# Rebalancing the final row scaling of the first layer's node table between ScalarE and VectorE, with its stores and the tail order of both engines

A Trainium2 kernel in raw Bass, reviewed for correctness before it was run.

## The reference

~~~python
import numpy as np
import jax
import jax.numpy as jnp
def _softmax(x, axis=-1):
    return jax.nn.softmax(x, axis=axis)
def _gelu(x):
    return jax.nn.gelu(x, approximate=True)
def _silu(x):
    return jax.nn.silu(x)
def _sigmoid(x):
    return jax.nn.sigmoid(x)
def _layernorm(x, axis=-1, eps=1e-05):
    m = jnp.mean(x, axis=axis, keepdims=True)
    v = jnp.var(x, axis=axis, keepdims=True)
    return (x - m) / jnp.sqrt(v + eps)
def _scatter_add(tgt, idx, src, axis=0):
    return tgt.at[idx].add(src)
def _segment_sum(src, seg, n):
    return jax.ops.segment_sum(src, seg, n)
kernel_name = 'mk_gps_d1_gnn_r8_fda3bc'
def setup_inputs(seed: int=0):
    np.random.seed(seed)
    _w = jnp.asarray
    def _rec_inputs():
        import jax
        import jax.numpy as jnp
        _gk = jax.random.key(seed)
        x = -0.000124 + 1 * jax.random.normal(jax.random.fold_in(_gk, 1), (6250, 256), jnp.float32)
        src = jax.random.randint(jax.random.fold_in(_gk, 2), (200000,), 0, 6250, jnp.int32)
        dst = jax.random.randint(jax.random.fold_in(_gk, 3), (200000,), 0, 6250, jnp.int32)
        _o = jnp.argsort(dst, stable=True)
        src = src[_o]
        dst = dst[_o]
        edge_weight = jax.random.uniform(jax.random.fold_in(_gk, 12), (200000,), jnp.float32, 0.0, 0.999999)
        return (x, src, dst, edge_weight)
    x, src, dst, edge_weight = _rec_inputs()
    def _L0_gnn_setup():
        import jax, jax.numpy as jnp
        import numpy as np
        N_NODES = 18870
        N_EDGES = 150000
        DIM = 256
        EPS = 1e-05
        def _layer_norm(x, g, b):
            mu = jnp.mean(x, axis=-1, keepdims=True)
            var = jnp.mean(jnp.square(x - mu), axis=-1, keepdims=True)
            return (x - mu) * jax.lax.rsqrt(var + EPS) * g + b
        def _gcn_conv(x, edge_index, edge_weight, W, b):
            n = x.shape[0]
            row, col = (edge_index[0], edge_index[1])
            loop = jnp.arange(n, dtype=row.dtype)
            row = jnp.concatenate([row, loop])
            col = jnp.concatenate([col, loop])
            ew = jnp.concatenate([edge_weight, jnp.ones((n,), dtype=x.dtype)])
            deg = jax.ops.segment_sum(ew, col, num_segments=n)
            dis = jnp.where(deg > 0, jax.lax.rsqrt(jnp.where(deg > 0, deg, 1.0)), 0.0)
            norm = dis[row] * ew * dis[col]
            h = x @ W.T
            msg = h[row] * norm[:, None]
            out = jax.ops.segment_sum(msg, col, num_segments=n)
            return out + b
        def _block(x, edge_index, edge_weight, g, bln, W, b):
            h = _layer_norm(x, g, bln)
            h = _gcn_conv(h, edge_index, edge_weight, W, b)
            h = jax.nn.relu(h)
            return x + h
        key = jax.random.key(seed)
        ks = jax.random.split(key, 8)
        s = 0.05
        return {'x': jax.random.normal(ks[0], (N_NODES, DIM), dtype=jnp.float32), 'edge_index': jax.random.randint(ks[1], (2, N_EDGES), 0, N_NODES, dtype=jnp.int64) if jax.config.jax_enable_x64 else jax.random.randint(ks[1], (2, N_EDGES), 0, N_NODES).astype(jnp.int32), 'edge_weight': jax.random.uniform(ks[2], (N_EDGES,), dtype=jnp.float32), 'ln6_g': jnp.ones((DIM,), jnp.float32), 'ln6_b': jnp.zeros((DIM,), jnp.float32), 'W6': jax.random.normal(ks[3], (DIM, DIM), jnp.float32) * s, 'b6': jnp.zeros((DIM,), jnp.float32), 'ln7_g': jnp.ones((DIM,), jnp.float32), 'ln7_b': jnp.zeros((DIM,), jnp.float32), 'W7': jax.random.normal(ks[4], (DIM, DIM), jnp.float32) * s, 'b7': jnp.zeros((DIM,), jnp.float32), 'Wp': jax.random.normal(ks[5], (DIM, DIM), jnp.float32) * s, 'bp': jnp.zeros((DIM,), jnp.float32)}
    _L0_gnn_all = _L0_gnn_setup()
    _L0_gnn_in = {k: v for k, v in _L0_gnn_all.items() if k in ('ln6_g', 'ln6_b', 'W6', 'b6', 'ln7_g', 'ln7_b', 'W7', 'b7', 'Wp', 'bp')}
    del _L0_gnn_all
    def _L0_mix_setup():
        import jax, jax.numpy as jnp
        import numpy as np
        NHEAD = 8
        ATT_EPS = 1e-06
        LN_EPS = 1e-05
        def _layernorm(x, g, b):
            mu = jnp.mean(x, axis=-1, keepdims=True)
            var = jnp.mean(jnp.square(x - mu), axis=-1, keepdims=True)
            return (x - mu) * jax.lax.rsqrt(var + LN_EPS) * g + b
        key = jax.random.key(seed)
        ks = jax.random.split(key, 7)
        N, L, C = (4, 2048, 256)
        s = 1.0 / np.sqrt(C)
        return {'x': jax.random.normal(ks[0], (N, L, C), jnp.float32), 'Wq': jax.random.normal(ks[1], (C, C), jnp.float32) * s, 'Wk': jax.random.normal(ks[2], (C, C), jnp.float32) * s, 'Wv': jax.random.normal(ks[3], (C, C), jnp.float32) * s, 'Wm': jax.random.normal(ks[4], (C, C), jnp.float32) * s, 'W1': jax.random.normal(ks[5], (2 * C, 2 * C), jnp.float32) * (1.0 / np.sqrt(2 * C)), 'W2': jax.random.normal(ks[6], (2 * C, C), jnp.float32) * (1.0 / np.sqrt(2 * C)), 'g1': jnp.ones((C,), jnp.float32), 'b1': jnp.zeros((C,), jnp.float32), 'g2': jnp.ones((C,), jnp.float32), 'b2': jnp.zeros((C,), jnp.float32)}
    _L0_mix_all = _L0_mix_setup()
    _L0_mix_in = {k: v for k, v in _L0_mix_all.items() if k in ('Wq', 'Wk', 'Wv', 'Wm', 'W1', 'W2', 'g1', 'b1', 'g2', 'b2')}
    del _L0_mix_all
    def _L0_ffn_setup():
        import jax, jax.numpy as jnp
        import numpy as np
        B, S, D, E, H, K = (4, 512, 256, 8, 512, 2)
        key = jax.random.key(seed)
        ks = jax.random.split(key, 6)
        x = jax.random.normal(ks[0], (B, S, D), jnp.float32)
        Wg = jax.random.normal(ks[1], (D, E), jnp.float32) * 0.02
        bg = jnp.zeros((E,), jnp.float32)
        W1 = jax.random.normal(ks[2], (E, D, H), jnp.float32) * 0.02
        b1 = jnp.zeros((E, H), jnp.float32)
        W2 = jax.random.normal(ks[3], (E, H, D), jnp.float32) * 0.02
        b2 = jnp.zeros((E, D), jnp.float32)
        return {'x': x, 'Wg': Wg, 'bg': bg, 'W1': W1, 'b1': b1, 'W2': W2, 'b2': b2}
    _L0_ffn_all = _L0_ffn_setup()
    _L0_ffn_in = {k: v for k, v in _L0_ffn_all.items() if k in ('Wg', 'bg', 'W1', 'b1', 'W2', 'b2')}
    del _L0_ffn_all
    return {'x': x, 'src': src, 'dst': dst, 'edge_weight': edge_weight, 'L0_gnn_ln6_g': _L0_gnn_in['ln6_g'], 'L0_gnn_ln6_b': _L0_gnn_in['ln6_b'], 'L0_gnn_W6': _L0_gnn_in['W6'], 'L0_gnn_b6': _L0_gnn_in['b6'], 'L0_gnn_ln7_g': _L0_gnn_in['ln7_g'], 'L0_gnn_ln7_b': _L0_gnn_in['ln7_b'], 'L0_gnn_W7': _L0_gnn_in['W7'], 'L0_gnn_b7': _L0_gnn_in['b7'], 'L0_gnn_Wp': _L0_gnn_in['Wp'], 'L0_gnn_bp': _L0_gnn_in['bp'], 'L0_mix_Wq': _L0_mix_in['Wq'], 'L0_mix_Wk': _L0_mix_in['Wk'], 'L0_mix_Wv': _L0_mix_in['Wv'], 'L0_mix_Wm': _L0_mix_in['Wm'], 'L0_mix_W1': _L0_mix_in['W1'], 'L0_mix_W2': _L0_mix_in['W2'], 'L0_mix_g1': _L0_mix_in['g1'], 'L0_mix_b1': _L0_mix_in['b1'], 'L0_mix_g2': _L0_mix_in['g2'], 'L0_mix_b2': _L0_mix_in['b2'], 'L0_ffn_Wg': _L0_ffn_in['Wg'], 'L0_ffn_bg': _L0_ffn_in['bg'], 'L0_ffn_W1': _L0_ffn_in['W1'], 'L0_ffn_b1': _L0_ffn_in['b1'], 'L0_ffn_W2': _L0_ffn_in['W2'], 'L0_ffn_b2': _L0_ffn_in['b2']}
def reference(x, src, dst, edge_weight, L0_gnn_ln6_g, L0_gnn_ln6_b, L0_gnn_W6, L0_gnn_b6, L0_gnn_ln7_g, L0_gnn_ln7_b, L0_gnn_W7, L0_gnn_b7, L0_gnn_Wp, L0_gnn_bp, L0_mix_Wq, L0_mix_Wk, L0_mix_Wv, L0_mix_Wm, L0_mix_W1, L0_mix_W2, L0_mix_g1, L0_mix_b1, L0_mix_g2, L0_mix_b2, L0_ffn_Wg, L0_ffn_bg, L0_ffn_W1, L0_ffn_b1, L0_ffn_W2, L0_ffn_b2):
    import jax
    import jax.numpy as jnp
    def _L0_gnn_ref(x, edge_index, edge_weight, ln6_g, ln6_b, W6, b6, ln7_g, ln7_b, W7, b7, Wp, bp):
        import jax, jax.numpy as jnp
        import numpy as np
        N_NODES = 18870
        N_EDGES = 150000
        DIM = 256
        EPS = 1e-05
        def _layer_norm(x, g, b):
            mu = jnp.mean(x, axis=-1, keepdims=True)
            var = jnp.mean(jnp.square(x - mu), axis=-1, keepdims=True)
            return (x - mu) * jax.lax.rsqrt(var + EPS) * g + b
        def _gcn_conv(x, edge_index, edge_weight, W, b):
            n = x.shape[0]
            row, col = (edge_index[0], edge_index[1])
            loop = jnp.arange(n, dtype=row.dtype)
            row = jnp.concatenate([row, loop])
            col = jnp.concatenate([col, loop])
            ew = jnp.concatenate([edge_weight, jnp.ones((n,), dtype=x.dtype)])
            deg = jax.ops.segment_sum(ew, col, num_segments=n)
            dis = jnp.where(deg > 0, jax.lax.rsqrt(jnp.where(deg > 0, deg, 1.0)), 0.0)
            norm = dis[row] * ew * dis[col]
            h = x @ W.T
            msg = h[row] * norm[:, None]
            out = jax.ops.segment_sum(msg, col, num_segments=n)
            return out + b
        def _block(x, edge_index, edge_weight, g, bln, W, b):
            h = _layer_norm(x, g, bln)
            h = _gcn_conv(h, edge_index, edge_weight, W, b)
            h = jax.nn.relu(h)
            return x + h
        x = _block(x, edge_index, edge_weight, ln6_g, ln6_b, W6, b6)
        x = _block(x, edge_index, edge_weight, ln7_g, ln7_b, W7, b7)
        return x @ Wp.T + bp
    def _L0_mix_ref(x, Wq, Wk, Wv, Wm, W1, W2, g1, b1, g2, b2):
        import jax, jax.numpy as jnp
        import numpy as np
        NHEAD = 8
        ATT_EPS = 1e-06
        LN_EPS = 1e-05
        def _layernorm(x, g, b):
            mu = jnp.mean(x, axis=-1, keepdims=True)
            var = jnp.mean(jnp.square(x - mu), axis=-1, keepdims=True)
            return (x - mu) * jax.lax.rsqrt(var + LN_EPS) * g + b
        N, L, C = x.shape
        H = NHEAD
        D = C // H
        q = (x @ Wq).reshape(N, L, H, D)
        k = (x @ Wk).reshape(N, L, H, D)
        v = (x @ Wv).reshape(N, L, H, D)
        Q = jax.nn.elu(q) + 1.0
        K = jax.nn.elu(k) + 1.0
        v = v / L
        KV = jnp.einsum('nshd,nshv->nhdv', K, v)
        Z = 1.0 / (jnp.einsum('nlhd,nhd->nlh', Q, K.sum(axis=1)) + ATT_EPS)
        msg = jnp.einsum('nlhd,nhdv,nlh->nlhv', Q, KV, Z) * L
        msg = msg.reshape(N, L, C) @ Wm
        msg = _layernorm(msg, g1, b1)
        h = jnp.concatenate([x, msg], axis=-1) @ W1
        h = jax.nn.relu(h) @ W2
        msg = _layernorm(h, g2, b2)
        return x + msg
    def _L0_ffn_ref(x, Wg, bg, W1, b1, W2, b2):
        import jax, jax.numpy as jnp
        import numpy as np
        B, S, D, E, H, K = (4, 512, 256, 8, 512, 2)
        Bv, Sv, Dv = x.shape
        gate_scores = x @ Wg + bg
        _, idx = jax.lax.top_k(gate_scores, K)
        mask = jax.nn.one_hot(idx, E, dtype=x.dtype).sum(axis=-2)
        xf = x.reshape(-1, Dv)
        mf = mask.reshape(-1, E)
        h = jax.nn.gelu(jnp.einsum('td,edh->teh', xf, W1) + b1[None], approximate=False)
        y = jnp.einsum('teh,ehd->ted', h, W2) + b2[None]
        out = jnp.einsum('ted,te->td', y, mf)
        return out.reshape(Bv, Sv, Dv)
    edge_index = jnp.stack([src, dst])
    xn = _layernorm(x, axis=-1)
    x = x + _L0_gnn_ref(xn, edge_index, edge_weight, L0_gnn_ln6_g, L0_gnn_ln6_b, L0_gnn_W6, L0_gnn_b6, L0_gnn_ln7_g, L0_gnn_ln7_b, L0_gnn_W7, L0_gnn_b7, L0_gnn_Wp, L0_gnn_bp) + _L0_mix_ref(xn[None], L0_mix_Wq, L0_mix_Wk, L0_mix_Wv, L0_mix_Wm, L0_mix_W1, L0_mix_W2, L0_mix_g1, L0_mix_b1, L0_mix_g2, L0_mix_b2)[0]
    x = x + _L0_ffn_ref(_layernorm(x, axis=-1)[None], L0_ffn_Wg, L0_ffn_bg, L0_ffn_W1, L0_ffn_b1, L0_ffn_W2, L0_ffn_b2)[0]
    return x
_drawn_inputs = setup_inputs
def setup_inputs(seed=0):
    import zlib
    import numpy as np
    out = dict(_drawn_inputs(seed))
    spreads = {'L0_gnn_ln6_g': (1.0, 0.6),
     'L0_gnn_ln6_b': (0.0, 0.32),
     'L0_gnn_b6': (0.0, 0.314),
     'L0_gnn_ln7_g': (1.0, 0.6),
     'L0_gnn_ln7_b': (0.0, 0.38),
     'L0_gnn_b7': (0.0, 0.321),
     'L0_gnn_bp': (0.0, 0.1),
     'L0_mix_g1': (1.0, 0.2),
     'L0_mix_b1': (0.0, 0.1),
     'L0_mix_g2': (1.0, 0.2),
     'L0_mix_b2': (0.0, 0.1),
     'L0_ffn_bg': (0.0, 0.1),
     'L0_ffn_b1': (0.0, 0.548),
     'L0_ffn_b2': (0.0, 0.1)}
    factors = {}
    for name, (base, spread) in spreads.items():
        noise = np.random.default_rng([zlib.crc32(name.encode()), seed]).standard_normal(out[name].shape)
        drawn = base * np.exp(spread * noise) if base else spread * noise
        out[name] = jnp.asarray(drawn.astype(out[name].dtype))
    for name, factor in factors.items():
        out[name] = (out[name] * factor).astype(out[name].dtype)
    return out
~~~

## The kernel before

This version passed the check below.

Parts that the change does not touch are left out, as marked.

~~~python
from contextlib import ExitStack
import numpy as np
import concourse.bass as bass
from concourse import mybir
ALU = mybir.AluOpType
ACT = mybir.ActivationFunctionType
AX = mybir.AxisListType
F32 = mybir.dt.float32
I32 = mybir.dt.int32
BF16 = mybir.dt.bfloat16
F16 = mybir.dt.float16
P = 128
N_NODES, N_EDGES, D = 6250, 200000, 256
KB = D // P
W = -(-N_NODES // P)
NCH = -(-N_EDGES // P)
U = 4
PIECES = 8
STATIC = U * PIECES
OWN = STATIC - 1
SLOTS = OWN
S_SLOTS = 16
EARLY = (8, 16)
LO_MIN = 1
DEG = OWN + 5
PACK = 4
FRONT = 8
NCOL = -(-(NCH + 1) // 8) * 8
NO_EDGES = NCH
RB = -(-NCH // P)
REST_FROM = NCOL + FRONT
DCOL = NCOL + FRONT
EDGE_LINKS = 6
HEADS, HD = 8, 32
HPB = P // HD
NE, HID = 8, 512
HBLK = HID // P
EW_COLS = NE * (KB * HID + HBLK * D)
EW_STEP = -(-EW_COLS // W // 8) * 8
Z_UP, W_UP, H_UP = 1024.0, 1024.0, 256.0
HALVES = ((0, 0), (0, 1), (1, 0))
EPS = 1e-5
ATT_EPS = 1e-6
Q, QN = 4, P // 4
PARTS = 3
XG = 7
X_FIRST = 3
CUTS = (0, 4 * XG, 6 * XG, W)
H_DVE = CUTS[2]
RSQRT_BITS = 0x5F3759DF
NEWTON = 3
LN_LINKS = 5 + 3 * NEWTON
L1_LINKS = 2 * LN_LINKS + 6
FIRST_LOADS = 4
WEIGHT_LOADS = 16
LATE = NE // 2
N_CONSTS = 25
TURN = 6
ROOT_LINKS = 6 + 3 * NEWTON
assert (W - 1) % TURN == 0 and TURN % 2 == 0 and W % XG == 0 and Q * W <= 256 and DEG % PACK == 0 and PACK * QN == P
class Chain:
    def __init__(self, eng, sem, before, per, turn):
        self.eng, self.sem, self.before, self.per, self.turn, self.n = eng, sem, before, per, turn, 0
    def link(self, ins):
        self.n += 1
        ins.then_inc(self.sem, 1)
        self.eng.wait_ge(self.sem, self.turn * self.per + (self.before + self.n))
def gps_kernel(nc, x, src_cols, dst_cols, ew_cols, dst_rows, vecs, W6T, W7T, WpT, Wq, Wk, Wv, Wm, W1, W2,
               ln_cols, mix_cols, Wg, bg, eW, eb1, eb2, out):
    with ExitStack() as ctx:
        def sb(name, shape, dt=F32):
            return ctx.enter_context(nc.sbuf_tensor(name, shape, dt))
        sems = {}
        class Sems:
            def __getitem__(self, name):
                if name not in sems:
                    sems[name] = ctx.enter_context(nc.semaphore(name))
                return sems[name]
        s = Sems()
        dve_, act_, pe_, pool_, sp_ = nc.vector, nc.scalar, nc.tensor, nc.gpsimd, nc.sync
        xn_d = nc.dram_tensor("xn_d", [(W + 1) * P, D], F32).ap()
        h1_d = nc.dram_tensor("h1_d", [(W + 2) * P, D], F32).ap()
        h2_d = nc.dram_tensor("h2_d", [(W + 2) * P, D], F32).ap()
        x1_d = nc.dram_tensor("x1_d", [(W + 1) * P, D], F32).ap()
        r_d = nc.dram_tensor("r_d", [(W + 1) * P, D], F32).ap()
# ... lines 86 to 122 left out
        w_s1 = sb("w_s1", [P, W]); w_s2 = sb("w_s2", [P, W]); w_s3 = sb("w_s3", [P, W])
        dis = sb("dis", [P, W + 1])
        idx_all = sb("idx_all", [P, W, OWN], I32); idx_r = sb("idx_r", [P, 1], I32)
        gs = sb("gs", [P, SLOTS, D]); gr = sb("gr", [P, D])
# ... lines 127 to 143 left out
        bank = [ctx.enter_context(nc.psum_tensor(f"bank{i}", [P, 512], F32)) for i in range(8)]
# ... lines 145 to 157 left out
        dst_i = dst_f[:, :].bitcast(I32)
        xh = experts[:, 0:W * D].rearrange("p (t d) -> p t d", t=W)
        class Carve:
            def __init__(self, flat, at, end):
                self.flat, self.at, self.end = flat, at, end
            def take(self, n, dt=F32):
                words = n if dt == F32 else -(-n // 2)
                piece = self.flat[:, self.at:self.at + words]
                self.at += words
                assert self.at <= self.end
                return piece if dt == F32 else piece.bitcast(dt)
        ffn_room = Carve(w1[:, :, :].rearrange("p k n -> p (k n)"), 0, 2 * KB * HID)
        hT = [hT0]
# ... lines 171 to 202 left out
        def expert_of(w, k):
            return (w, k + LATE) if k < NE - LATE else (w + 1, k - (NE - LATE))
        (T_LO, T_SHARED, T_REST, T_OFF, T_OFF2, T_N, T_BASE, T_BASE2, T_DREST, T_DOFF, T_DN, T_DBASE) = range(12)
        TABLES = 12
# ... lines 207 to 221 left out
        def _(sp):
            sp.dma_start(drow_i, dst_rows).then_inc(s["rows_in"], 16)
            for dst_t, src_t in ((dst_i, dst_cols), (ew[:, :], ew_cols), (src_row[:, :], src_cols)):
                sp.dma_start(dst_t, src_t).then_inc(s["edges_in"], 16)
            for i in range(0, W, XG):
                sp.dma_start(xh[:, i:i + XG, :],
                             x[i * P:(i + XG) * P, :].rearrange("(t p) d -> p t d", p=P)
                             ).then_inc(s["x_first" if i < X_FIRST * XG else "x_in"], 16)
            n = 0
            for t, a in ((w6, W6T), (w7, W7T), (wk, Wk)):
                sp.dma_start(t[:, :, :], a.rearrange("(k p) n -> p k n", p=P)).then_inc(s["weights_first"], 16)
            with nc.allow_non_contiguous_dma(reason="a few columns"):
                sp.dma_start(lncol[:, :, :], ln_cols).then_inc(s["weights_first"], 16)
            for t, a in ((wp, WpT), (wq, Wq), (wv, Wv), (wm, Wm), (w1, W1), (w2, W2)):
                sp.dma_start(t[:, :, :], a.rearrange("(k p) n -> p k n", p=P)).then_inc(s["weights_in"], 16)
                n += 1
            for i in range(5):
                sp.dma_start(vec[:, i, :], vecs[i:i + 1, :].to_broadcast([P, D])).then_inc(s["weights_in"], 16)
                n += 1
            with nc.allow_non_contiguous_dma(reason="a few columns"):
                sp.dma_start(mixcol[:, :, :], mix_cols).then_inc(s["weights_in"], 16)
                sp.dma_start(wg[:, :, :], Wg.rearrange("(k p) n -> p k n", p=P)).then_inc(s["weights_in"], 16)
                sp.dma_start(bgr[:, :], bg.to_broadcast([P, NE])).then_inc(s["weights_in"], 16)
                sp.dma_start(eb1c[:, :, :], eb1).then_inc(s["weights_in"], 16)
                sp.dma_start(eb2r[:, :], eb2).then_inc(s["weights_in"], 16)
                n += 5
            assert n == WEIGHT_LOADS
            sp.wait_ge(s["consts"], N_CONSTS)
            for table, b in ((xn_d, W), (h1_d, 0), (h1_d, W + 1), (h2_d, W + 1), (x1_d, W), (r_d, 0)):
                sp.dma_start(rows(table, b), zero_tile[:, :]).then_inc(s["blank_out"], 16)
            def tile(t, b):
                r0 = sp.snap(t * P) if not isinstance(t, int) else t * P
                sp.wait_ge(s["xn_done"], t + 1)
                sp.dma_start(xn_d[bass.ds(r0, P), :], t_b[b][:, :]).then_inc(s[f"xn_out{b}"], 16)
            def h1_rows(g):
                sp.dma_start(h1_d[(g * XG + 1) * P:((g + 1) * XG + 1) * P, :].rearrange("(t p) d -> p t d", p=P),
                             xh[:, g * XG:(g + 1) * XG, :]).then_inc(s["h1_out"], 16)
            tile(0, 0)
            with sp.Fori(0, CUTS[2] // 2) as p:
                tile(2 * p + 1, 1)
                tile(2 * p + 2, 0)
            for g in range(2):
                sp.wait_ge(s["h_act"], (g + 1) * XG)
                h1_rows(g)
            with sp.Fori(CUTS[2] // 2, (W - 1) // 2) as p:
                tile(2 * p + 1, 1)
                tile(2 * p + 2, 0)
            for g in range(2, H_DVE // XG):
                sp.wait_ge(s["h_act"], (g + 1) * XG)
                h1_rows(g)
            for t, n in ((H_DVE, 4), (H_DVE + 4, XG - 4)):
                sp.wait_ge(s["h_dve"], t + n - H_DVE)
                sp.dma_start(h1_d[(t + 1) * P:(t + n + 1) * P, :].rearrange("(t p) d -> p t d", p=P),
                             xh[:, t:t + n, :]).then_inc(s["h1_out"], 16)
            sp.wait_ge(s["blank_out"], 16 * 6)
            sp.wait_ge(s["kv_acc"], W)
            sp.wait_ge(s["h1_out"], 16 * (W // XG + 1))
            for b in range(2):
                sp.wait_ge(s[f"xn_out{b}"], 16 * ((W + 1 - b) // 2))
            sp.sem_inc(s["table1"], 1)
            sp.dma_start(hself[:, :], rows(h1_d, 1)).then_inc(s["self_in"], 16)
            sp.dma_start(u1[:, :], rows(xn_d, 0)).then_inc(s["xn_in"], 16)
            def window1(w, last=False):
                here, after, after2, piece = w * P, (w + 1) * P, (w + 2) * P, w * EW_STEP
                if not last:
                    here, after, after2, piece = sp.snap(here), sp.snap(after), sp.snap(after2), sp.snap(piece)
                sp.wait_ge(s["ew_low"], w)
                sp.dma_start(ew_in[:, :], eW[:, bass.ds(piece, EW_STEP)]).then_inc(s["experts_in"], 16)
                sp.wait_ge(s["self_used"], w + 1)
                sp.dma_start(hself[:, :], h1_d[bass.ds(after2, P), :]).then_inc(s["self_in"], 16)
                sp.wait_ge(s["r_done"], w)
                sp.dma_start(u2[:, :], x[bass.ds(here, P), :]).then_inc(s["x_again"], 16)
                sp.wait_ge(s["xn1_tp"], w + 1)
                sp.wait_ge(s["xn_kept"], w + 1)
                sp.dma_start(u1[:, :], xn_d[bass.ds(after, P), :]).then_inc(s["xn_in"], 16)
                sp.wait_ge(s["h2_done"], w + 1)
                sp.dma_start(h2_d[bass.ds(here, P), :], u4[:, :]).then_inc(s["h2_out"], 16)
                sp.wait_ge(s["x1_done"], w + 1)
                sp.dma_start(x1_d[bass.ds(here, P), :], u5[:, :]).then_inc(s["x1_out"], 16)
                if last:
                    sp.wait_ge(s["h2_done"], W + 1)
                    sp.dma_start(rows(h2_d, W), u4[:, :]).then_inc(s["h2_out"], 16)
                if last:
                    sp.wait_ge(s["h2_out"], 16 * (W + 1))
                    sp.sem_inc(s["table2"], 1)
                sp.wait_ge(s["r_done"], w + 1)
                sp.dma_start(r_d[bass.ds(after, P), :], u6[:, :]).then_inc(s["r_out"], 16)
            with sp.Fori(0, W - 1) as w:
                window1(w)
            window1(W - 1, last=True)
# ... lines 312 to 321 left out
            def r_tile(w):
                sp.wait_ge(s["x3_done"], w)
                sp.dma_start(u2[:, :], rows(r_d, w)).then_inc(s["r_in"], 16)
            with sp.Fori(0, W) as w:
                here, nxt, nxt2 = sp.snap(w * P), sp.snap((w + 1) * P), sp.snap((w + 2) * P)
                sp.wait_ge(s["x3_done"], w)
# ... lines 328 to 341 left out
        def _(pool):
# ... lines 343 to 364 left out
            const(pool.memset(fold, 0.0))
            const(pool.memset(dis[:, 0:1], 0.0))
            const(pool.iota(win_first[:, 0:W], [[P, W]], channel_multiplier=0, allow_small_or_imprecise_dtypes=True))
            const(pool.iota(chunk_id[:, :], [[P, RB]], channel_multiplier=1, allow_small_or_imprecise_dtypes=True))
# ... lines 369 to 395 left out
            def degrees_rest(t):
                lo = own_column(pool, t)
                after, off = degree_columns(pool, t)
                with pool.Fori(after - 1, lo + (OWN - DEG + FRONT), 1) as c:
                    pool.wait_ge(s["deg_rest_set"], c + off + 1)
                    pool.tensor_tensor(own_r, dst_all[:, bass.ds(c, 1)], win_first[:, bass.ds(t, 1)],
# ... lines 402 to 408 left out
            degrees_rest(0)
            with pool.Fori(0, (W - 1) // 2) as p:
                degrees_rest(2 * p + 1)
                degrees_rest(2 * p + 2)
            def gathers(layer, table):
# ... lines 414 to 427 left out
                def rest(n_rest, base):
                    with pool.Fori(0, n_rest, 1) as i:
                        pool.wait_ge(s["idx_rest_set"], base + i + 1)
                        pool.sem_inc(s["gate"], 1)
# ... lines 432 to 444 left out
        def _(act):
            act.wait_ge(s["consts"], N_CONSTS)
            def xn_tile(t, b, p):
                act.wait_ge(s[f"xn_out{b}"], 16 * p)
                if not isinstance(t, int):
                    act.wait_ge(s["kv_acc"], t - 1)
                act.activation(t_b[b][:, :], xh[:, bass.ds(t, 1), :], ACT.Identity, scale=rstd_all[:, bass.ds(t, 1)],
                               bias=shift_all[:, bass.ds(t, 1)]).then_inc(s["xn_done"], 1)
            def turned(t):
# ... lines 454 to 456 left out
            def key_exp(t):
# ... lines 458 to 461 left out
                act.activation(u3[:, :], u2[:, :], ACT.Exp, scale=-1.0).then_inc(s["k_exp"], 1)
            def scaled(t):
                act.activation(xh[:, bass.ds(t, 1), :], xh[:, bass.ds(t, 1), :], ACT.Copy,
                               scale=dis[:, bass.ds(t + 1, 1)]).then_inc(s["h_act"], 1)
            def degrees_out(i):
                act.wait_ge(s["deg_fold"], i + 1)
                act.copy(deg_w[:, CUTS[i]:CUTS[i + 1]], bank[2][:, 0:CUTS[i + 1] - CUTS[i]]).then_inc(s["deg_out"], 1)
            def pair(p, scale=None, out=None, part=1):
                for b in (0, 1):
                    t = 2 * p + b
                    key_exp(t)
                    if scale is not None:
                        act.wait_ge(s["dis_set"], part)
                        scaled(scale + 2 * b)
                    turned(t + 1)
                    if b == 0 and out is not None:
                        degrees_out(out)
                    if not isinstance(t, int):
                        xn_tile(t + 2, b, p + 1)
                    elif t + 2 < W:
                        act.wait_ge(s["kv_acc"], t + 1)
                        xn_tile(t + 2, b, p + 1)
                    if scale is not None:
                        scaled(scale + 2 * b + 1)
            act.wait_ge(s["shift_ps"], 2)
            act.copy(hb[:, 0, :], bank[1][0:1, 0:D])
            act.copy(hb[:, 1, :], bank[2][0:1, 0:D])
            for k in range(KB):
                act.activation(w6[:, k, :], w6[:, k, :], ACT.Copy, scale=lncol[:, 0, k:k + 1])
                a = act.activation(w7[:, k, :], w7[:, k, :], ACT.Copy, scale=lncol[:, 2, k:k + 1])
            a.then_inc(s["weights_set"], 1)
            act.wait_ge(s["shift_ps"], 3)
            act.copy(u8[:, :], wide(2)).then_inc(s["weights_set"], 1)
            act.wait_ge(s["stats_set"], 1)
            xn_tile(0, 0, 0)
            xn_tile(1, 1, 0)
            act.wait_ge(s["shift_ps"], 4)
            act.copy(w1bias[:, :], bank[3][:, 0:HBLK])
            turned(0)
            for k in range(KB):
                a = act.activation(w1[:, KB + k, :], w1[:, KB + k, :], ACT.Copy, scale=mixcol[:, 0, k:k + 1])
            a.then_inc(s["weights_set"], 1)
            first, second = CUTS[1] // 2, CUTS[2] // 2
            with act.Fori(0, first) as p:
                pair(p)
            pair(first, out=0)
            pair(first + 1)
            with act.Fori(first + 2, second) as p:
                pair(p, scale=4 * p - 4 * (first + 2))
            n = 4 * (second - first - 2)
            pair(second, scale=n, out=1)
            pair(second + 1, scale=n + 4)
            assert n + 8 == CUTS[1]
            pair(second + 2, scale=n + 8, part=2)
            degrees_out(2)
            key_exp(W - 1)
            with act.Fori(n + 12, H_DVE) as t:
                scaled(t)
            act.wait_ge(s["kv_acc"], W)
            act.copy(u6[:, :], wide(6)).then_inc(s["kxT_set"], 1)
            def next_h(w):
                act.wait_ge(s["z1_tp"], w + 1)
                act.wait_ge(s["h7_ps"], w)
                act.copy(zT[:, :, :], half(1)).then_inc(s["z1T_set"], 1)
            def next_h_scaled(w):
                act.wait_ge(s["h7_ps"], w + 1)
                act.wait_ge(s["h2_out"], 16 * w)
                act.activation(u4[:, :], wide(7), ACT.Copy, scale=dis[:, bass.ds(w, 1)]).then_inc(s["h2_done"], 1)
            with act.Fori(0, W) as w:
                act.wait_ge(s["xn1_tp"], w + 1)
                act.wait_ge(s["hh_ps"], w)
                act.copy(xT[:, :, :], half(5)).then_inc(s["xn1T_set"], 1)
                act.wait_ge(s["q_min"], w + 1)
                act.activation(t_a[1][:, :], t_a[0][:, :], ACT.Exp).then_inc(s["q_exp"], 1)
                act.wait_ge(s["x1_done"], w)
                act.copy(xn_keep[:, :], u1[:, :]).then_inc(s["xn_kept"], 1)
                act.wait_ge(s["experts_in"], 16 * (w + 1))
                act.activation(ew_part[0][:, bass.ds(w * EW_STEP, EW_STEP)], ew_in[:, :], ACT.Copy,
                               scale=W_UP).then_inc(s["ew_high"], 1)
                next_h(w)
                act.wait_ge(s["msg_tp"], w + 1)
                act.wait_ge(s["m_ps"], w)
                act.copy(mT[:, :, :], half(5)).then_inc(s["msgT_set"], 1)
                next_h_scaled(w)
                act.wait_ge(s["mn_tp"], w + 1)
                act.copy(nT[:, :, :], half(5)).then_inc(s["mnT_set"], 1)
                act.wait_ge(s["hh_ps"], w + 1)
                act.wait_ge(s["y1_ps"], w)
                for j in range(HBLK):
                    act.activation(hT[0][:, j, :], bank[6][:, j * P:(j + 1) * P], ACT.Relu,
                                   bias=w1bias[:, j:j + 1]).then_inc(s["hr_done"], 1)
            next_h(W)
            next_h_scaled(W)
# ... lines 555 to 557 left out
            def window2(w, epilogue=True):
                if epilogue:
                    act.wait_ge(s["x2_tp"], w + 1)
                    act.wait_ge(s["p_ps"], w)
                    act.copy(xT[:, :, :], half(1)).then_inc(s["x2T_set"], 1)
                for k in range(NE if epilogue else NE - LATE):
                    f, e = expert_of(w, k)
                    if epilogue and k == 3:
# ... lines 566 to 581 left out
                    act.activation(hT_part[e % 2][0][:, :, :], hid[e % 2], ACT.Copy,
                                   scale=H_UP).then_inc(s["h_high"], 1)
            with act.Fori(0, W) as w:
                window2(w)
            window2(W)
# ... lines 587 to 595 left out
        def layer_norm(dve, ch, *tiles):
            n = len(tiles)
            for i, (xin, _) in enumerate(tiles):
                last = dve.bn_stats(st[:, 6 * i:6 * i + 6], xin)
# ... lines 600 to 610 left out
        def _(dve):
# ... lines 612 to 637 left out
            dve.tensor_reduce(range_top[0:2 * W, :], range_t, AX.X, ALU.max).then_inc(s["range_top"], 1)
            for g in range(W // XG):
                dve.wait_ge(s["x_first" if g < X_FIRST else "x_in"], 16 * (X_FIRST if g < X_FIRST else W // XG - X_FIRST))
                for t in range(g * XG, (g + 1) * XG):
                    dve.bn_stats(st_all[:, t, :], xh[:, t, :]).then_inc(s["bn_all"], 1)
            dve.wait_ge(s["bn_all"], W)
            def stat(i):
# ... lines 645 to 684 left out
            while step < W:
                dve.tensor_copy(rg[:, b:b + 2, 0:step], rg[:, a:a + 2, 0:step])
                ch.link(dve.tensor_tensor(rg[:, b:b + 2, step:W], rg[:, a:a + 2, step:W], rg[:, a:a + 2, 0:W - step], ALU.add))
                a, b, step = b, (11 if b == 9 else 9), 2 * step
            total = rg[:, a, W - 1:W]
            base, base_deg, spare, spare2 = row(13), row(14), row(15), row(4)
# ... lines 691 to 723 left out
            def degrees_weighted(t, b, lo, following=None):
# ... lines 725 to 727 left out
                dve.tensor_tensor(oh_node[b], iota_nc.unsqueeze(1).to_broadcast(shape), own_n.unsqueeze(2).to_broadcast(shape),
                                  ALU.is_equal)
                lo_next = own_column(dve, following) if following is not None else None
                dve.wait_ge(s["dve_deg"], t + 1)
                dve.tensor_tensor(oh_w[b], oh_q.unsqueeze(1).to_broadcast([P, PARTS, Q, DEG]),
# ... lines 733 to 747 left out
            def keys(t):
                dve.wait_ge(s["k_exp"], 2 * t + 2)
                dve.wait_ge(s["kv_acc"], t)
                dve.scalar_tensor_tensor(out=u1[:, :], in0=wide(3), scalar=0.0, in1=u3[:, :], op0=ALU.max,
                                         op1=ALU.add).then_inc(s["k_done"], 1)
            def key_sum(t):
                dve.wait_ge(s["k_done"], t + 1)
                dve.wait_ge(s["k_summed"], t + 1)
                dve.scalar_tensor_tensor(out=k_sum[:, :], in0=u1[:, :], scalar=valid[:, bass.ds(t, 1)], in1=k_sum[:, :],
                                         op0=ALU.mult, op1=ALU.add).then_inc(s["k_summed"], 1)
            def rows_h(t):
                dve.wait_ge(s["h_ps"], t + 1)
                dve.scalar_tensor_tensor(out=xh[:, bass.ds(t, 1), :].rearrange("p a b -> p (a b)"), in0=wide(7),
                                         scalar=rstd2_all[:, bass.ds(t, 1)], in1=u8[:, :], op0=ALU.mult,
                                         op1=ALU.add).then_inc(s["h_set"], 1)
            dve.wait_ge(s["weights_set"], 2)
            dve.wait_ge(s["pool_links"], EDGE_LINKS)
# ... lines 765 to 770 left out
            def root_steps(i):
                v, minus_half, y, w = (a[:, CUTS[i]:CUTS[i + 1]] for a in (deg_w, w_s2, w_s1, w_s3))
                one = dis[:, 1 + CUTS[i]:1 + CUTS[i + 1]]
                links = s["root_links"]
                n = ROOT_LINKS * i
                dve.wait_ge(s["deg_out"], i + 1)
                dve.scalar_tensor_tensor(out=v, in0=v, scalar=1.0, in1=deg_x[:, CUTS[i]:CUTS[i + 1]], op0=ALU.add,
                                         op1=ALU.add).then_inc(links, 1)
                yield
# ... lines 780 to 804 left out
                dve.wait_ge(links, n + 6 + 3 * NEWTON)
                dve.tensor_tensor(one, one, y, ALU.mult).then_inc(s["dis_set"], 1)
                yield
            def tiles(p, part=None):
                steps = root_steps(part) if part is not None else None
                lo = own_column(dve, TURN * p + 1)
                for j in range(TURN):
                    t, b = TURN * p + j, (j + 1) % 2
                    def aside():
                        if steps is not None and t >= CUTS[part + 1] + 2:
                            next(steps, None)
                    degrees_sum(t, 1 - b)
                    aside()
                    degrees_quarter(t + 1, lo)
                    aside()
                    lo_next = degrees_weighted(t + 1, b, lo, t + 2 if j < TURN - 1 else None)
                    aside()
                    keys(t)
                    aside()
                    rows_h(t)
                    aside()
                    key_sum(t)
                    aside()
                    index_list(t + 1, lo)
                    aside()
                    degrees_own(t + 1, b)
                    aside()
                    lo = lo_next
            first, second = -(-CUTS[1] // TURN), -(-CUTS[2] // TURN)
            assert TURN * first <= CUTS[1] + 2 and TURN * second <= CUTS[2] + 2
            with dve.Fori(0, first) as p:
                tiles(p)
            tiles(first, 0)
            with dve.Fori(first + 1, second) as p:
                tiles(p)
            tiles(second, 1)
            assert TURN * (second + 1) == W - 1
            degrees_sum(W - 1, 0)
            last_w = slice(CUTS[2], W)
            dve.wait_ge(s["deg_out"], len(CUTS) - 1)
            deg, y, mh, tmp = (v[:, last_w] for v in (deg_w, w_s1, w_s2, w_s3))
            ch.link(dve.scalar_tensor_tensor(out=deg, in0=deg, scalar=1.0, in1=deg_x[:, last_w], op0=ALU.add, op1=ALU.add))
            ch.link(dve.tensor_scalar(dis[:, 1 + CUTS[2]:], deg, 0.0, None, ALU.is_gt))
            ch.link(dve.tensor_scalar(deg, deg, float(np.finfo(np.float32).tiny), None, ALU.max))
            inv_sqrt(dve, ch, deg, mh, y, tmp)
            dve.tensor_tensor(dis[:, 1 + CUTS[2]:], dis[:, 1 + CUTS[2]:], y, ALU.mult).then_inc(s["dis_set"], 1)
            keys(W - 1)
            rows_h(W - 1)
            key_sum(W - 1)
            dve.wait_ge(s["dis_set"], len(CUTS) - 1)
            dve.wait_ge(s["h_set"], W)
            for t in range(H_DVE, W):
                dve.tensor_scalar(xh[:, t, :], xh[:, t, :], dis[:, t + 1:t + 2], None, ALU.mult).then_inc(s["h_dve"], 1)
            dve.wait_ge(s["kv_acc"], W)
            dve.tensor_copy(u5[:, :], wide(5)).then_inc(s["kxT_set"], 1)
            dve.wait_ge(s["deg_fold"], len(CUTS))
            for k in range(KB):
                dve.tensor_tensor(kvx[:, k, 0:P].rearrange("p (h d) -> p h d", h=HPB),
                                  half(3)[:, k, :].rearrange("p (h d) -> p h d", h=HPB),
                                  headmask[:, :].unsqueeze(2).to_broadcast([P, HPB, HD]), ALU.mult)
                last = dve.tensor_scalar(kvx[:, k, P:P + HPB], headmask[:, :], key_total[:, k:k + 1], None, ALU.mult)
            last.then_inc(s["kvx_set"], 1)
            dve.tensor_tensor(vec[:, 5, :], vec[:, 4, :], vec[:, 2, :], ALU.add)
            dve.memset(u3[:, :], 0.0).then_inc(s["z1_done"], 1)
            def scatter_group(v, k, lo, shared=None):
                dve.wait_ge(s["main_used"], v + k * U + U)
                slot = k * U % S_SLOTS
                for j in range(U):
                    q = k * U + j
                    c = lo + (q - 1) if q else shared
                    m = dve.tensor_scalar(ss[:, slot + j, :], iw[:, :], dst_f[:, bass.ds(c, 1)],
                                          ew[:, bass.ds(c, 1)], ALU.is_equal, ALU.mult)
                m.then_inc(s["main_set"], U)
            def scatter_rest(lo, after, off):
                with dve.Fori(after - 1, lo, 1) as c:
                    dve.wait_ge(s["rest_used"], c + off + 1)
                    dve.tensor_copy(idx_r[:, :], src_row[:, bass.ds(c, 1)]).then_inc(s["idx_rest_set"], 1)
                    dve.tensor_scalar(sr[:, :], iw_rest[:, :], dst_f[:, bass.ds(c, 1)], ew[:, bass.ds(c, 1)],
                                      ALU.is_equal, ALU.mult).then_inc(s["rest_set"], 1)
            def set_window(layer, w, node_w):
                dve.tensor_scalar(iw[:, :], iota_p[:, :], win_first[:, bass.ds(node_w, 1)], None,
                                  ALU.add).then_inc(s["iw_set"], 1)
                dve.wait_ge(s["iw_set"], layer * W + w + 1)
            def set_rest(layer, w):
                dve.tensor_scalar(iw_rest[:, :], iota_p[:, :], win_first[:, bass.ds(w, 1)], None,
                                  ALU.add).then_inc(s["iw_rest_set"], 1)
                dve.wait_ge(s["iw_rest_set"], layer * W + w + 1)
            dve.wait_ge(s["tab_set"], TABLES)
            set_window(0, 0, 0)
            lo = own_column(dve, 0)
# ... lines 895 to 897 left out
            def window1(w, last=False):
# ... lines 899 to 949 left out
                dve.wait_ge(s["rest_used"], lo + off + 1)
                dve.scalar_tensor_tensor(out=t_b[1][:, :], in0=acc, scalar=dis[:, bass.ds(w + 1, 1)], in1=vec[:, 0, :],
                                         op0=ALU.mult, op1=ALU.add).then_inc(s["acc_read"], 1)
                scatter_group(v_next, 3, lo_next)
# ... lines 954 to 959 left out
                if last:
# ... lines 961 to 963 left out
                    y_ins, = layer_norm(dve, tc, (wide(4), t_c[1][:, :]))
                else:
                    dve.wait_ge(s["y1_ps"], w + 1)
                    z_ins, y_ins = layer_norm(dve, tc, (u5[:, :], u3[:, :]), (wide(4), t_c[1][:, :]))
# ... lines 968 to 973 left out
                dve.tensor_tensor(u6[:, :], t_c[1][:, :], t_c[0][:, :], ALU.add).then_inc(s["r_done"], 1)
                assert tc.n == tc.per + (LN_LINKS if last else 0), tc.n
            with dve.Fori(0, W - 1) as w:
                window1(w)
            window1(W - 1, last=True)
# ... lines 979 to 1002 left out
            def window2(w, msgs=True, epilogue=True):
# ... lines 1004 to 1006 left out
                tc = Chain(dve, s["dve_links"], ch.n + W * L1_LINKS + LN_LINKS, LN_LINKS + 5, w)
                for k in range(PIECES if epilogue else NE - LATE):
                    if k == NE - LATE:
                        dve.wait_ge(s["zc_high"], w + 1)
# ... lines 1011 to 1024 left out
                    if msgs and k == 3:
                        dve.wait_ge(s["self2_in"], 16 * (w + 1))
                        dve.scalar_tensor_tensor(out=hself[:, :], in0=hself[:, :], scalar=dis[:, bass.ds(w + 1, 1)],
                                                 in1=vec[:, 1, :], op0=ALU.mult, op1=ALU.add).then_inc(s["self2_done"], 1)
                    if msgs and k == 5:
# ... lines 1030 to 1063 left out
                if epilogue:
                    assert tc.n == tc.per, tc.n
                ends = NE if epilogue else NE - LATE
                hidden_low(*expert_of(w, ends - 1))
                add_expert(*expert_of(w, ends - 2))
                if msgs:
                    dve.wait_ge(s["rest_used"], lo + off + 1)
                    dve.wait_ge(s["self2_done"], w + 1)
                    dve.scalar_tensor_tensor(out=u7[:, :], in0=acc, scalar=dis[:, bass.ds(w + 1, 1)], in1=hself[:, :],
                                             op0=ALU.mult, op1=ALU.add).then_inc(s["acc2_read"], 1)
                    scatter_group(v_next, 3, lo_next)
# ... lines 1075 to 1079 left out
                add_expert(*expert_of(w, ends - 1))
            with dve.Fori(0, W) as w:
                window2(w)
            window2(W, msgs=False)
            window2(W + 1, msgs=False, epilogue=False)
        @block.tensor
        def _(pe):
# ... lines 1087 to 1137 left out
            def degrees_rest(b, n, base):
                with pe.Fori(0, n, 1) as i:
                    pe.wait_ge(s["deg_rest_set"], base + i + (REST_FROM + 2))
                    mm(rest_bank(b), ohr, ew_r, False, True,
                       skip_group_check=True).then_inc(s["deg_rest_used"], 1)
                mm(bank[4 * b][0:1, D:D + 1], zero_b[:, 0:1], zero_b[:, 0:1], True, True).then_inc(s["deg_ps"], 1)
            def degrees_fold(i):
                pe.wait_ge(s["prep_set"], 2 + Q)
                pe.wait_ge(s["deg_sum"], CUTS[i + 1])
                pe.wait_ge(s["deg_out"], i)
                for q in range(Q):
                    m = mm(bank[2][:, 0:CUTS[i + 1] - CUTS[i]], fold[:, q, :], deg_m[:, CUTS[i]:CUTS[i + 1], q], q == 0,
                           q == Q - 1)
                m.then_inc(s["deg_fold"], 1)
            def tile(t):
                pe.wait_ge(s["xT_set"], t + 1)
                by_rows(3, xT, wk, s["k_ps"])
                pe.wait_ge(s["h_set"], t)
                by_rows(7, xT, w6, s["h_ps"])
            def key_rows(t, b):
# ... lines 1158 to 1161 left out
            def pair(p, fold_part=None, last=False):
                for b in (1, 0):
# ... lines 1164 to 1171 left out
                    if last and not b:
                        degrees_fold(len(CUTS) - 2)
                    tile(t + 1)
            turn(0, 0)
# ... lines 1176 to 1178 left out
            degrees_rest(0, *degree_table(pe, 0))
            with pe.Fori(0, CUTS[1] // 2) as p:
                pair(p)
            pair(CUTS[1] // 2, 0)
            with pe.Fori(CUTS[1] // 2 + 1, CUTS[2] // 2) as p:
                pair(p)
            pair(CUTS[2] // 2, 1)
            pair(CUTS[2] // 2 + 1)
            pair((W - 1) // 2 - 1, last=True)
            key_rows(W - 1, 0)
# ... lines 1189 to 1197 left out
            def messages(turn, v, k, fresh=False):
                pe.wait_ge(s["main_set"], v + k * U + U)
                for q in range(k * U, k * U + U):
                    if q:
                        pe.wait_ge(s[f"main_in{q - 1}"], 16 * (turn + 1))
                    mm(acc, ss[:, q % S_SLOTS, :], gs[:, q - 1 if q else OWN - 1, :], fresh and q == 0, True,
                       skip_group_check=True).then_inc(s["main_used"], 1)
            def rest_messages(n, base):
                with pe.Fori(0, n, 1) as i:
                    pe.wait_ge(s["rest_set"], base + i + (REST_FROM + 1))
                    pe.wait_ge(s["rest_in"], (base + i) * 16 + 16)
# ... lines 1209 to 1226 left out
            def window1(w, last=False):
# ... lines 1228 to 1231 left out
                for k in range(PIECES):
# ... lines 1233 to 1262 left out
                    if k == 6:
                        pe.wait_ge(s["mnT_set"], w + 1)
                        pe.wait_ge(s["hr_done"], HBLK * w)
                        for j in range(HBLK):
                            for i in range(2 * KB):
                                m = mm(bank[6][:, j * P:(j + 1) * P], w1[:, i, j * P:(j + 1) * P],
                                       (xT if i < KB else nT)[:, i % KB, :], i == 0, i == 2 * KB - 1)
                        m.then_inc(s["hh_ps"], 1)
                        if not last:
# ... lines 1272 to 1302 left out
            def expert_out(w, e):
                pe.wait_ge(s["h_low"], NE * w + e + 1)
                pe.wait_ge(s["facc"], (NE + 1) * w + (e if e >= 2 else e - 1))
                for i in range(HBLK):
                    for b, a in HALVES:
# ... lines 1308 to 1355 left out
def kernel(**inputs):
# ... lines 1357 to 1385 left out
    args = [nc.dram_tensor(f"in_{n}", v.shape, mybir.dt.from_np(v.dtype), kind="ExternalInput").ap()
            for n, v in arrays.items()]
    out = nc.dram_tensor("out", ((W + 2) * P, D), F32, kind="ExternalOutput").ap()
# ... lines 1389 to 1392 left out
~~~

## The change

The pass that multiplies each row tile of `xh` by its degree factor `dis` before storing it to `h1_d` is shared out again so that neither engine trails at the end of the preparation phase. ScalarE scales tiles 0 to 34 and the last three. VectorE takes seven tiles while it would otherwise wait for the last degree sums, and four more after the last roots. The store queue follows the new split, and VectorE postpones its last key sum so that the scaled rows leave earlier.

~~~diff
--- before.py
+++ after.py
@@ -45,9 +45,10 @@
 PARTS = 3
 XG = 7
 X_FIRST = 3
 CUTS = (0, 4 * XG, 6 * XG, W)
-H_DVE = CUTS[2]
+H_DVE = CUTS[2] - XG
+H_BOTH = CUTS[2] + 4
 RSQRT_BITS = 0x5F3759DF
 NEWTON = 3
 LN_LINKS = 5 + 3 * NEWTON
 L1_LINKS = 2 * LN_LINKS + 6
@@ -268,10 +269,13 @@
                 tile(2 * p + 2, 0)
             for g in range(2, H_DVE // XG):
                 sp.wait_ge(s["h_act"], (g + 1) * XG)
                 h1_rows(g)
-            for t, n in ((H_DVE, 4), (H_DVE + 4, XG - 4)):
-                sp.wait_ge(s["h_dve"], t + n - H_DVE)
+            for t, n in ((H_DVE, XG), (CUTS[2], H_BOTH - CUTS[2]), (H_BOTH, W - H_BOTH)):
+                if t < H_BOTH:
+                    sp.wait_ge(s["h_dve"], t + n - H_DVE)
+                else:
+                    sp.wait_ge(s["h_act"], H_DVE + n)
                 sp.dma_start(h1_d[(t + 1) * P:(t + n + 1) * P, :].rearrange("(t p) d -> p t d", p=P),
                              xh[:, t:t + n, :]).then_inc(s["h1_out"], 16)
             sp.wait_ge(s["blank_out"], 16 * 6)
             sp.wait_ge(s["kv_acc"], W)
@@ -512,11 +516,15 @@
             pair(second, scale=n, out=1)
             pair(second + 1, scale=n + 4)
             assert n + 8 == CUTS[1]
             pair(second + 2, scale=n + 8, part=2)
+            for t in range(n + 12, H_DVE):
+                scaled(t)
             degrees_out(2)
             key_exp(W - 1)
-            with act.Fori(n + 12, H_DVE) as t:
+            act.wait_ge(s["dis_set"], len(CUTS) - 1)
+            act.wait_ge(s["h_set"], W)
+            for t in range(H_BOTH, W):
                 scaled(t)
             act.wait_ge(s["kv_acc"], W)
             act.copy(u6[:, :], wide(6)).then_inc(s["kxT_set"], 1)
             def next_h(w):
@@ -839,8 +847,12 @@
                 tiles(p)
             tiles(second, 1)
             assert TURN * (second + 1) == W - 1
             degrees_sum(W - 1, 0)
+            dve.wait_ge(s["dis_set"], 2)
+            dve.wait_ge(s["h_set"], CUTS[2])
+            for t in range(H_DVE, CUTS[2]):
+                dve.tensor_scalar(xh[:, t, :], xh[:, t, :], dis[:, t + 1:t + 2], None, ALU.mult).then_inc(s["h_dve"], 1)
             last_w = slice(CUTS[2], W)
             dve.wait_ge(s["deg_out"], len(CUTS) - 1)
             deg, y, mh, tmp = (v[:, last_w] for v in (deg_w, w_s1, w_s2, w_s3))
             ch.link(dve.scalar_tensor_tensor(out=deg, in0=deg, scalar=1.0, in1=deg_x[:, last_w], op0=ALU.add, op1=ALU.add))
@@ -849,13 +861,13 @@
             inv_sqrt(dve, ch, deg, mh, y, tmp)
             dve.tensor_tensor(dis[:, 1 + CUTS[2]:], dis[:, 1 + CUTS[2]:], y, ALU.mult).then_inc(s["dis_set"], 1)
             keys(W - 1)
             rows_h(W - 1)
-            key_sum(W - 1)
             dve.wait_ge(s["dis_set"], len(CUTS) - 1)
             dve.wait_ge(s["h_set"], W)
-            for t in range(H_DVE, W):
+            for t in range(CUTS[2], H_BOTH):
                 dve.tensor_scalar(xh[:, t, :], xh[:, t, :], dis[:, t + 1:t + 2], None, ALU.mult).then_inc(s["h_dve"], 1)
+            key_sum(W - 1)
             dve.wait_ge(s["kv_acc"], W)
             dve.tensor_copy(u5[:, :], wide(5)).then_inc(s["kxT_set"], 1)
             dve.wait_ge(s["deg_fold"], len(CUTS))
             for k in range(KB):
~~~

## The check

The check is the build for the chip, then a run in the instruction-level simulator with its race detector on. The run must end, and the outputs must be finite and agree with the reference within bounds. The ways it can end:

A. it passes
B. a data race: two accesses to the same memory (SBUF, PSUM or DRAM) that nothing orders, a PSUM bank conflict among them
C. a semaphore race: a wait that different increments can meet, or an increment or clear that is not ordered with a wait and can change what the wait sees
D. deadlock or hang: instructions wait on each other for ever, whether the build finds the cycle, the simulator stops, or the run times out
E. NaN or inf turns up in an output or on the way
F. wrong values: finite, but they differ from the reference by more than the check allows
G. a read of memory that was never written or still holds another tile's data, or an access out of bounds
H. the build refuses the kernel: no space, an operand or instruction that the hardware rules do not allow, or a check of the builder such as low-precision accumulation
I. the chip stops the program with an error

## The review, before the run

Numbers: W = 49, CUTS = (0, 28, 42, 49), H_DVE = 35, H_BOTH = 46.

**Coverage of the tiles.** The ScalarE pairs scale 0..31 (n = 20, and the last pair starts at 28). `range(n + 12, H_DVE)` adds 32..34 and `range(H_BOTH, W)` adds 46..48. VectorE takes 35..41 and then 42..45. Every tile is scaled exactly once.

**Counts.** `h_act` ends at 35 + 3 = 38, and SP waits for `H_DVE + n` = 38. `h_dve` reaches 7 and then 11, and SP waits for 7 and 11. The remaining group waits on `h_act` are 7, 14, 21, 28 and 35. `h1_out` gets 2 + 3 + 3 = 8 DMAs, which matches `16 * (W // XG + 1)`. Each of these semaphores has one producing engine. Safe.

**Operands of the scaling.**
- VectorE tiles 35..41 need `dis` columns 36..42, written by the second root part, and `rows_h` up to 41. The waits `dis_set >= 2` and `h_set >= 42` cover both.
- A covering wait or an explicit drain is needed even on one engine: the Trainium skill's VectorE page says the pipeline drain does not make a same-engine read after write safe.
- ScalarE tiles 46..48 wait for `dis_set` 3 and `h_set` 49. `dis` has 50 columns, so column 49 is in range.
- ScalarE tiles 32..34 follow `pair(second + 2, ..., part=2)`, which already waited for the second part.
- The two engines touch disjoint tiles of `xh`. The later reuse of that memory for expert weights comes after SP's `h1_out` wait.

**Deadlock.** ScalarE runs `degrees_out(2)` and `key_exp(48)` before its new waits. VectorE therefore gets `deg_out` 3 and `k_exp` 98, and can finish the roots, `keys(48)` and `rows_h(48)`. PE's fold of the last part needs only `degrees_sum(48)`, which precedes the new VectorE block. There is no cycle.

**Moved key sum: least trust.** `key_sum(W - 1)` reads `in0=u1[:, :]`. SP later overwrites the same buffer with `sp.dma_start(u1[:, :], rows(xn_d, 0))`.

In the old order `key_sum(48)` came before the `h_dve` loop. SP's wait for the last `h_dve` increment therefore put that read ahead of the DMA. In the new order the last `h_dve` increment belongs to tile 45 and comes before `key_sum(W - 1)`.

The edges that SP collects before the `u1` load, besides `consts` and `xn_done`, whose increments come before the key sum, are these:
- `h_dve >= 11`: VectorE up to tile 45, before the key sum.
- `h_act >= 38`: ScalarE, whose latest edges from VectorE are `dis_set` 3 and `h_set` 49, both before the key sum.
- `kv_acc >= 49`: PE's `key_rows(48)`. Its body is not shown, but it most plausibly waits for `k_done`, which `keys(48)` increments before the key sum.
- `blank_out`, `h1_out` and `xn_out`: SP's own DMAs.

None of them carries completion of `key_sum(48)`. Its `k_summed` increment most likely feeds the key-total matmul behind the fourth `deg_fold`, and SP does not wait for that here. The `kxT_set` increment comes later, and SP waits for it nowhere before the load.

The VectorE read of `u1` and the DMA write of `u1` are therefore unordered. In time the read probably wins easily: one 256-column operation against the `h1` stores that SP must see complete. Values would then be right, but a happens-before detector should report the pair. The suspicion closes only if the hidden `key_rows` body waits on `k_summed`.

**Numerics.** The same product is formed on another engine in fp32, so no bound is threatened. No new memory, PSUM bank or operand shape appears. The `xh[:, t, :]` times `dis` form was already in use on VectorE, and integer arguments to `scaled` were already in use on ScalarE.

Chances: A 20, B 73, C 2, D 2, E 0, F 1, G 1, H 1, I 0.

Forecast: B

## The result

The version failed with a data race.

~~~text
RaceCondition: Single-core race (core 0)
WRITE(u1) without proper synchronization with prior op READ(u1) which is DVE instruction #689, but this WRITE is only synchronized with DVE instructions through #688. The current op is SDMA packets on HWDGE queue of SP (qSPDynamicHW) engines 0,1,2,3,4,5,6,7,8,9,10,11,12,13,14,15 (#95 on engine 0).
Prior Instruction I-18574 : DVE TensorScalarPtr wait:S[k_summed]>=49 out=[dt.float32@u4_set:[[256, 128], [1, 256]]] in=[dt.float32@u1_set:[[256, 128], [1, 256]], dt.float32@valid_set+48:[[49, 128], [1, 1]], dt.float32@u4_set:[[256, 128], [1, 256]]] op0=AluOpType.mult reverse0=False op1=AluOpType.add reverse1=False apply_transpose=False is_tensor_scalar_addr=False is_scalar_tensor_tensor=True is_tensor_tensor_scan=False negate_second_output=False  update:S[k_summed]++1
Current Instruction I-177 :  SP DMACopy out=[dt.float32@u1_set:[[256, 128], [1, 256]]] in=[dt.float32@xn_d_set:[[256, 128], [1, 256]]] queue=qSPDynamicHW mode=Copy oob_is_err=True cce_op=AluOpType.bypass single_packet=False ant_dge_precooked=True  update:S[xn_in]+=16
~~~

## The repair

A later version passed the same check. Against the failing version:

~~~diff
--- before.py
+++ after.py
@@ -856,23 +856,23 @@
             dve.wait_ge(s["deg_out"], len(CUTS) - 1)
             deg, y, mh, tmp = (v[:, last_w] for v in (deg_w, w_s1, w_s2, w_s3))
             ch.link(dve.scalar_tensor_tensor(out=deg, in0=deg, scalar=1.0, in1=deg_x[:, last_w], op0=ALU.add, op1=ALU.add))
             ch.link(dve.tensor_scalar(dis[:, 1 + CUTS[2]:], deg, 0.0, None, ALU.is_gt))
             ch.link(dve.tensor_scalar(deg, deg, float(np.finfo(np.float32).tiny), None, ALU.max))
             inv_sqrt(dve, ch, deg, mh, y, tmp)
             dve.tensor_tensor(dis[:, 1 + CUTS[2]:], dis[:, 1 + CUTS[2]:], y, ALU.mult).then_inc(s["dis_set"], 1)
             keys(W - 1)
             rows_h(W - 1)
+            key_sum(W - 1)
             dve.wait_ge(s["dis_set"], len(CUTS) - 1)
             dve.wait_ge(s["h_set"], W)
             for t in range(CUTS[2], H_BOTH):
                 dve.tensor_scalar(xh[:, t, :], xh[:, t, :], dis[:, t + 1:t + 2], None, ALU.mult).then_inc(s["h_dve"], 1)
-            key_sum(W - 1)
             dve.wait_ge(s["kv_acc"], W)
             dve.tensor_copy(u5[:, :], wide(5)).then_inc(s["kxT_set"], 1)
             dve.wait_ge(s["deg_fold"], len(CUTS))
             for k in range(KB):
                 dve.tensor_tensor(kvx[:, k, 0:P].rearrange("p (h d) -> p h d", h=HPB),
                                   half(3)[:, k, :].rearrange("p (h d) -> p h d", h=HPB),
                                   headmask[:, :].unsqueeze(2).to_broadcast([P, HPB, HD]), ALU.mult)
                 last = dve.tensor_scalar(kvx[:, k, P:P + HPB], headmask[:, :], key_total[:, k:k + 1], None, ALU.mult)
             last.then_inc(s["kvx_set"], 1)
~~~

## Which parts matter

Each of these was run through the same check:

- only the part of the repair at lines 865 to 865 (from `dve.wait_ge(s["dis_set"], len(CUTS) - 1)`) of the failing version: failed with a data race ("RaceCondition: Single-core race (core 0) / READ(u4) without proper synchronization with prior op WRITE(u4) which is DVE instruction #685, but this READ is only synchronized with DVE instructions through #684. / Prior Instruction I-18568 : DVE TensorScalarPtr wait:S[k_summed]>=49 out=[dt.float32@u4_set:[[256, 128], [1, 256]]] in=[dt.float32@u1_set:[[256, 128], [1, 256]], dt.float32@valid_set+48:[[49, 128], [1, 1]], dt.float32@u4_set:[[256, 128], [1, 256]]] op0=AluOpType.mult reverse0=False op1=AluOpType.add reverse1=False apply_transpose=False is_tensor_s")
- only the part of the repair at lines 869 to 869 (from `key_sum(W - 1)`) of the failing version: deadlocked ("DeadlockException: Deadlock detected! / simulate(): machine quiescent with 36 timeline(s) still parked — deadlock: /   core 0 I-16462: parked on SemWait { wait: SyncWait { sync_type: semaphore, id: 123, ant_name: Some("xn1_tp"), wait_mode: sem_ge_reg, wait_value: None, wait_reg: Some("Activation_tmp_16459") }, receive_overhead_ns: 4 }")

## Why

**The two accesses.** The tool pairs a write of `u1` by an SP DMA with a read of `u1` by VectorE. The write comes from `sp.dma_start(u1[:, :], rows(xn_d, 0)).then_inc(s["xn_in"], 16)`, which loads the first window's rows. The read is `in0=u1[:, :]` in `key_sum(W - 1)`; the operand `valid_set+48` identifies t = 48.

**How the order was lost.** Before the change, VectorE ran `key_sum(W - 1)` and then the `h_dve` loop. SP's wait for the last `h_dve` increment therefore also covered the key sum. The change puts `key_sum(W - 1)` after `for t in range(CUTS[2], H_BOTH):`. The eleventh `h_dve` increment now belongs to tile 45, the instruction just before the key sum.

**The numbers.** The key sum is DVE #689 in the failing run. In the run that only adds an early key sum, in front of the same four scalings, that key sum is #685. So in the failing version #685 to #688 are the scalings of tiles 42 to 45. SP's wait `t + n - H_DVE` = 42 + 4 - 35 = 11 reaches exactly #688, which is where the tool says the synchronisation stops.

SP's other waits before the load add nothing later. `h_act` at 38 reaches VectorE through `dis_set` and `h_set`, both before #685. The message also settles that `kv_acc` at 49 does not carry the key sum, although the body of `key_rows` is left out.

**The repair.** It moves `key_sum(W - 1)` back in front of the waits and the last scaling loop. The eleventh `h_dve` increment again follows the key sum in VectorE's order, so SP's existing wait covers the read. This is a cure: the load can no longer be issued before the read. The new split of tiles, the seven early VectorE scalings, SP's changed waits and ScalarE's tail are unchanged in the passing version and have no part in the fault.

**The parts.** Both halves of the move are needed.

- With only the added line, the last key sum runs twice. Both wait for `k_summed` ≥ 49, a value already reached before the first of them increments it. The second's read of `u4` (the storage of `k_sum`) is thus not ordered after the first's write by that wait. The tool reports a read of `u4` ordered only through #684, which is `rows_h(W - 1)` and fits the `h_set` wait. The message is cut before it names the reader, so the second key sum is an inference.
- With only the deletion, the last key sum never runs. Its `k_summed` increment is missing, and tile 48 is absent from the total. The run deadlocks. The parked instruction shown waits on `xn1_tp`. In ScalarE's code that wait opens each trip of the window loop, after the copy into `u6`. The code that raises `xn1_tp` and the consumer of the last `k_summed` value are left out. VectorE's `dve.wait_ge(s["deg_fold"], len(CUTS))` needs a fourth increment, while the printed code points to only three folds: one printed `degrees_fold` call and the parts 0 and 1 passed to `pair` as `fold_part`, whose use is left out. A hidden step that waits for the missing increment is therefore likely, but it is not shown.

**Not settled.** No run shows whether the load overtook the read or any value was wrong.

## On a chip

No semaphore would order the two on a chip either, and if the load won, the last tile's contribution to the key sum would be built from `xn` rows. It would be unlikely to win: VectorE has one 256-column operation left, while SP must first see the store of tiles 42 to 45 complete, and the Trainium skill's DMA page gives a DMA about 2 µs of fixed cost. This rests on that page and the code; no chip run is shown.

## The review in hindsight

The forecast was right, and so was the pair of accesses. The deciding step was to list every edge SP holds before the `u1` load and ask of each whether it follows the key sum: "In the new order the last `h_dve` increment belongs to tile 45 and comes before `key_sum(W - 1)`." The tool's "only synchronized with DVE instructions through #688" is that statement in numbers.

The review left one exit open, that the unprinted `key_rows` body might wait on `k_summed`, and the run closed it.

One loose phrase did no harm. "PE's fold of the last part needs only `degrees_sum(48)`" passes over `pe.wait_ge(s["deg_out"], i)` and the `prep_set` wait in the same function. For i = 2 the former needs two `deg_out` increments, and ScalarE issues both before `degrees_out(2)`, so the conclusion that this change adds no deadlock there stands.

## What to carry to other kernels

When an instruction moves past one that increments a semaphore, list every buffer the moved instruction reads or writes, and find which waits covered it only because it stood before that increment. Through that wait alone, an engine that waits for the last increment of a loop is ordered at most with what precedes that increment on the producing engine, and with nothing after it. Move such an instruction whole: a duplicated or dropped instruction also changes the counts that its own semaphore's waits rely on, and both partial runs here failed.
